# SSM kernel-generation prologue: range reduction in turns, step exponential and second factor moved from VectorE to GpSimd, ScalarE activations reordered

A Trainium2 kernel in raw Bass, reviewed for correctness before it was run.

## The reference

~~~python
import numpy as np
import jax
import jax.numpy as jnp
def _softmax(x, axis=-1):
    return jax.nn.softmax(x, axis=axis)
def _gelu(x):
    return jax.nn.gelu(x, approximate=True)
def _silu(x):
    return jax.nn.silu(x)
def _sigmoid(x):
    return jax.nn.sigmoid(x)
def _layernorm(x, axis=-1, eps=1e-05):
    m = jnp.mean(x, axis=axis, keepdims=True)
    v = jnp.var(x, axis=axis, keepdims=True)
    return (x - m) / jnp.sqrt(v + eps)
def _scatter_add(tgt, idx, src, axis=0):
    return tgt.at[idx].add(src)
def _segment_sum(src, seg, n):
    return jax.ops.segment_sum(src, seg, n)
kernel_name = 'mk_cond_resid_d2_seqx_r8_f7ff6c'
def setup_inputs(seed: int=0):
    np.random.seed(seed)
    _w = jnp.asarray
    def _rec_inputs():
        import jax
        import jax.numpy as jnp
        _rk = jax.random.key(seed)
        x = -0.0003929 + 0.9999 * jax.random.normal(jax.random.fold_in(_rk, 1), (128, 32, 512), jnp.float32)
        _lenS = 32 - jax.random.randint(jax.random.fold_in(_rk, 7), (128,), 0, max(1, 32 // 4) + 1, jnp.int32)
        _lenS2 = 32 - jax.random.randint(jax.random.fold_in(_rk, 8), (128,), 0, max(1, 32 // 4) + 1, jnp.int32)
        itok_B_78_3631 = jax.random.randint(jax.random.fold_in(_rk, 11), (128,), 78, 454, jnp.int32)
        itok_B_2_6 = jax.random.randint(jax.random.fold_in(_rk, 12), (128,), 2, 7, jnp.int32)
        return (x, itok_B_78_3631, itok_B_2_6)
    x, itok_B_78_3631, itok_B_2_6 = _rec_inputs()
    def _L0_cond_setup():
        import math
        import jax, jax.numpy as jnp
        import numpy as np
        B, H, N, L = (16, 32, 64, 512)
        DT_MIN, DT_MAX = (0.001, 0.1)
        def _get_kernel(log_dt, C, log_A_real, A_imag, length):
            dt = jnp.exp(log_dt)
            Cc = C[..., 0] + 1j * C[..., 1]
            A = -jnp.exp(log_A_real) + 1j * A_imag
            dtA = A * dt[:, None]
            Ct = Cc * (jnp.exp(dtA) - 1.0) / A
            P = dtA[:, :, None] * jnp.arange(length, dtype=jnp.float32)
            K = 2.0 * jnp.einsum('hn,hnl->hl', Ct, jnp.exp(P)).real
            return K
        key = jax.random.key(seed)
        ks = jax.random.split(key, 5)
        u = jax.random.normal(ks[0], (B, H, L), dtype=jnp.float32)
        log_dt = jax.random.uniform(ks[1], (H,), dtype=jnp.float32) * (math.log(DT_MAX) - math.log(DT_MIN)) + math.log(DT_MIN)
        C = jax.random.normal(ks[2], (H, N, 2), dtype=jnp.float32)
        log_A_real = jnp.log(0.5 * jnp.ones((H, N), dtype=jnp.float32))
        A_imag = math.pi * jnp.broadcast_to(jnp.arange(N, dtype=jnp.float32), (H, N))
        D = jax.random.normal(ks[3], (H,), dtype=jnp.float32)
        length = jax.random.randint(ks[4], (B,), 1, L + 1, dtype=jnp.int32)
        return {'u': u, 'log_dt': log_dt, 'C': C, 'log_A_real': log_A_real, 'A_imag': A_imag, 'D': D, 'length': length}
    _L0_cond_all = _L0_cond_setup()
    _L0_cond_in = {k: v for k, v in _L0_cond_all.items() if k in ('log_dt', 'C', 'log_A_real', 'A_imag', 'D')}
    del _L0_cond_all
    def _L1_cond_setup():
        import jax, jax.numpy as jnp
        import numpy as np
        B, N, H, F = (4, 64, 512, 1376)
        L, R, RANK = (1, 16, 16)
        SCALE = 0.5
        key = jax.random.key(seed)
        ks = jax.random.split(key, 12)
        nrm = lambda k, shape, fan: jax.random.normal(k, shape, jnp.float32) * fan ** (-0.5)
        inp = {'x': jax.random.normal(ks[0], (B, N, H), jnp.float32), 'W_gate': nrm(ks[1], (F, H), H), 'W_up': nrm(ks[2], (F, H), H), 'W_down': nrm(ks[3], (H, F), F), 'A_gate': nrm(ks[4], (L, R, RANK, H), H), 'B_gate': nrm(ks[5], (L, R, F, RANK), RANK), 'A_up': nrm(ks[6], (L, R, RANK, H), H), 'B_up': nrm(ks[7], (L, R, F, RANK), RANK), 'A_down': nrm(ks[8], (L, R, RANK, F), F), 'B_down': nrm(ks[9], (L, R, H, RANK), RANK), 'lora_indices': jax.random.randint(ks[10], (B,), 0, R), 'layer_idx': 0}
        return inp
    _L1_cond_all = _L1_cond_setup()
    _L1_cond_in = {k: v for k, v in _L1_cond_all.items() if k in ('W_gate', 'W_up', 'W_down', 'A_gate', 'B_gate', 'A_up', 'B_up', 'A_down', 'B_down')}
    del _L1_cond_all
    return {'x': x, 'itok_B_78_3631': itok_B_78_3631, 'itok_B_2_6': itok_B_2_6, 'L0_cond_log_dt': _L0_cond_in['log_dt'], 'L0_cond_C': _L0_cond_in['C'], 'L0_cond_log_A_real': _L0_cond_in['log_A_real'], 'L0_cond_A_imag': _L0_cond_in['A_imag'], 'L0_cond_D': _L0_cond_in['D'], 'L1_cond_W_gate': _L1_cond_in['W_gate'], 'L1_cond_W_up': _L1_cond_in['W_up'], 'L1_cond_W_down': _L1_cond_in['W_down'], 'L1_cond_A_gate': _L1_cond_in['A_gate'], 'L1_cond_B_gate': _L1_cond_in['B_gate'], 'L1_cond_A_up': _L1_cond_in['A_up'], 'L1_cond_B_up': _L1_cond_in['B_up'], 'L1_cond_A_down': _L1_cond_in['A_down'], 'L1_cond_B_down': _L1_cond_in['B_down']}
def reference(x, itok_B_78_3631, itok_B_2_6, L0_cond_log_dt, L0_cond_C, L0_cond_log_A_real, L0_cond_A_imag, L0_cond_D, L1_cond_W_gate, L1_cond_W_up, L1_cond_W_down, L1_cond_A_gate, L1_cond_B_gate, L1_cond_A_up, L1_cond_B_up, L1_cond_A_down, L1_cond_B_down):
    import jax
    import jax.numpy as jnp
    def _L0_cond_ref(u, log_dt, C, log_A_real, A_imag, D, length):
        import math
        import jax, jax.numpy as jnp
        import numpy as np
        B, H, N, L = (16, 32, 64, 512)
        DT_MIN, DT_MAX = (0.001, 0.1)
        def _get_kernel(log_dt, C, log_A_real, A_imag, length):
            dt = jnp.exp(log_dt)
            Cc = C[..., 0] + 1j * C[..., 1]
            A = -jnp.exp(log_A_real) + 1j * A_imag
            dtA = A * dt[:, None]
            Ct = Cc * (jnp.exp(dtA) - 1.0) / A
            P = dtA[:, :, None] * jnp.arange(length, dtype=jnp.float32)
            K = 2.0 * jnp.einsum('hn,hnl->hl', Ct, jnp.exp(P)).real
            return K
        Bq, Hq, Lq = u.shape
        K = _get_kernel(log_dt, C, log_A_real, A_imag, Lq)
        n = 2 * Lq
        kf = jnp.fft.rfft(K, n=n)
        uf = jnp.fft.rfft(u, n=n)
        y = jnp.fft.irfft(uf * kf[None], n=n)[..., :Lq]
        y = y + u * D[:, None]
        mask = (jnp.arange(Lq)[None, :] < length[:, None]).astype(u.dtype)
        return y * mask[:, None, :]
    def _L1_cond_ref(x, W_gate, W_up, W_down, A_gate, B_gate, A_up, B_up, A_down, B_down, lora_indices, layer_idx):
        import jax, jax.numpy as jnp
        import numpy as np
        B, N, H, F = (4, 64, 512, 1376)
        L, R, RANK = (1, 16, 16)
        SCALE = 0.5
        def lora_add(base, inp, A, B):
            Ab = A[layer_idx][lora_indices]
            Bb = B[layer_idx][lora_indices]
            t = jnp.einsum('bri,bni->bnr', Ab, inp)
            return base + jnp.einsum('bor,bnr->bno', Bb, t) * SCALE
        gate = lora_add(jnp.einsum('bnh,fh->bnf', x, W_gate), x, A_gate, B_gate)
        up = lora_add(jnp.einsum('bnh,fh->bnf', x, W_up), x, A_up, B_up)
        act = jax.nn.silu(gate) * up
        down = lora_add(jnp.einsum('bnf,hf->bnh', act, W_down), act, A_down, B_down)
        return down
    x = x + _L0_cond_ref(x, L0_cond_log_dt, L0_cond_C, L0_cond_log_A_real, L0_cond_A_imag, L0_cond_D, itok_B_78_3631)
    x = x + _L1_cond_ref(x, L1_cond_W_gate, L1_cond_W_up, L1_cond_W_down, L1_cond_A_gate, L1_cond_B_gate, L1_cond_A_up, L1_cond_B_up, L1_cond_A_down, L1_cond_B_down, itok_B_2_6, 0)
    return x
_drawn_inputs = setup_inputs
def setup_inputs(seed=0):
    import zlib
    import numpy as np
    out = dict(_drawn_inputs(seed))
    spreads = {'L0_cond_log_A_real': (-0.6931471824645996, 0.2)}
    factors = {}
    for name, (base, spread) in spreads.items():
        noise = np.random.default_rng([zlib.crc32(name.encode()), seed]).standard_normal(out[name].shape)
        drawn = base * np.exp(spread * noise) if base else spread * noise
        out[name] = jnp.asarray(drawn.astype(out[name].dtype))
    for name, factor in factors.items():
        out[name] = (out[name] * factor).astype(out[name].dtype)
    return out
~~~

## The kernel before

This version passed the check below.

Parts that the change does not touch are left out, as marked.

~~~python
from contextlib import ExitStack
import concourse.bass as bass
from concourse import mybir
F32 = mybir.dt.float32
F16 = mybir.dt.float16
I32 = mybir.dt.int32
ALU = mybir.AluOpType
ACT = mybir.ActivationFunctionType
P = 128
NB, NH, NL = 128, 32, 512
NST = 64
FF = 1376
R = 16
NAD = 16
KL = NL // P
FT = (FF + P - 1) // P
FLAST = FF - (FT - 1) * P
FH0 = 6 * P
FH1 = FF - FH0
FHS = [FH0, FH1]
CA, CC = 16, 32
KROW = NL + P
NW = 2 * KL * FF + FT * NL
WD0 = 2 * KL * FF
WCH = WD0 // NH
TB = 8
NT = NB // TB
TOK = TB * NH
Q = TOK // P
assert WD0 % NH == 0 and WCH <= NL
S_X, S_W, S_T, S_ACT, S_T2 = 8.0, 256.0, 4.0, 4.0, 2.0
G_SCALE = S_X * S_W
O_SCALE = S_ACT * S_W
assert S_T * S_W == 0.5 * G_SCALE and S_T2 * S_W == 0.5 * O_SCALE
TWO_PI = 6.283185307179586
PI_HI = 6.28125
PI_LO = TWO_PI - PI_HI
LN2 = 0.6931471805599453
LN2_HI = 0.693145751953125
LN2_LO = LN2 - LN2_HI
MAGIC = 12582912.0
EXP_C = [1 / 5040, 1 / 720, 1 / 120, 1 / 24, 1 / 6, 0.5, 1.0, 1.0]
NLA = 2 * KL * R * NAD // 4
NLB = FF // 2
OFF_B = 4 * NLA
OFF_AD = OFF_B + 8 * NLB
NLD = 4 * FT * R
OFF_BD = OFF_AD + 4 * NLD
def build(nc, xt, wall, lora, par, dvec, length, adapter, out):
    ctx = ExitStack()
    with ctx:
        def sb(name, shape, dt):
            return ctx.enter_context(nc.sbuf_tensor(name, shape, dt))
        def sem(name):
            return ctx.enter_context(nc.semaphore(name))
        krev = nc.dram_tensor("krev", [NH, KROW], F32, kind="Internal").ap()
        a_scr = nc.dram_tensor("a_scr", [NAD, P, 2, 2 * KL * R], F16, kind="Internal").ap()
        b_scr = nc.dram_tensor("b_scr", [NAD, 3, R, 2, FF], F16, kind="Internal").ap()
        ad_scr = nc.dram_tensor("ad_scr", [NAD, P, 2, FT * R], F16, kind="Internal").ap()
        bd_scr = nc.dram_tensor("bd_scr", [NAD, 2, R, 2, NL], F16, kind="Internal").ap()
# ... lines 61 to 89 left out
        pair_sel = sb("pair_sel", [P, 2], F32)
        half_pi = sb("half_pi", [P, 1], F32)
        adapter_sb = sb("adapter_sb", [1, NB], I32)
        wf = [w_hi[:, :].bitcast(F32), w_lo[:, :].bitcast(F32)]
        NE = CA + CC + 1
        NX = NH * NE
        def tmp(i, n0, shape):
# ... lines 97 to 102 left out
            return v
        theta = tmp(0, 0, [NH, NE])
        turns = tmp(0, NX, [NH, NE])
        sin_t = tmp(0, 2 * NX, [NH, NE])
        cos_t = tmp(0, 3 * NX, [NH, NE])
        mag_t = tmp(0, 4 * NX, [NH, NE])
        FAC1, STEP, FAC2 = slice(0, CA), CA, slice(CA + 1, NE)
        abs_t = tmp(1, 0, [NH, NE])
        fac2 = tmp(1, NX, [NH, CC])
        g1 = tmp(1, 2 * NX, [NH, CA])
        g2 = tmp(1, 2 * NX + NH * CA, [NH, CA])
        ksb = tmp(1, 2 * NX + 2 * NH * CA + NH * CC, [NH, CC])
        at1 = 2 * NX + 2 * NH * CA + 2 * NH * CC
        lags = wf[1][:, at1:at1 + NE]
        ioti = wf[1][:, at1 + 64:at1 + 64 + KL * NB]
        leni = wf[1][:, at1 + 64 + KL * NB:at1 + 64 + KL * NB + NB].bitcast(I32)
        lenf = wf[1][:, at1 + 64 + KL * NB + NB:at1 + 64 + KL * NB + 2 * NB]
        at1 += 64 + KL * NB + 2 * NB
        zrow = wf[1][0:NH, at1:at1 + P]
        onehot = wf[1][0:1, at1 + P:at1 + P + CA]
        dval = wf[1][0:1, at1 + P + CA:at1 + P + CA + NH]
        small0 = at1 + P + CA + NH
        s0 = [0]
        def col(n=NH):
            s0[0] += n
            assert small0 + s0[0] <= NW // 2
            return wf[1][:, small0 + s0[0] - n:small0 + s0[0]]
        params = col(5 * NH)
        ex_in = params[:, 0:2 * NH]
        a_im, c_re, c_im = [params[:, i * NH:(i + 1) * NH] for i in (2, 3, 4)]
        ex_k, ex_r, ex_p, ex_o = [col(2 * NH) for _ in range(4)]
        a_re, d_re, d_im, e_re, e_im, w_re, w_im, den, ct_re, ct_im, u1, u2, coef_p, coef_q = \
            [col() for _ in range(14)]
        ps = ctx.enter_context(nc.psum_tensor("ps", [P, 8, 512], F32))
        s_par = sem("s_par")
        s_x = sem("s_x")
        s_pool = sem("s_pool")
        s_v = sem("s_v")
        s_a = sem("s_a")
        s_k = sem("s_k")
        s_kd = sem("s_kd")
        assert FT % 2 == 1
        HB = 4
        HT = 8
        B_AT = (2, 4)
        AD_AT = 6
        SPLIT_AT = {2: (0, 1), 3: (2,), 4: (3, 4), 5: (5,), 6: (6,), 7: (7, 8), 8: (9,), 9: (10,)}
        BD_AT = (2, 6)
        assert NH // HT * 2 == 8
        s_s = [sem(f"s_s{i}") for i in range(HB)]
        s_r = sem("s_r")
# ... lines 154 to 160 left out
        s_ah0 = sem("s_ah0")
        s_al0 = sem("s_al0")
        s_as = sem("s_as")
        s_bi = [sem(f"s_bi{i}") for i in range(2)]
        s_bh = sem("s_bh")
        s_bl = sem("s_bl")
        s_bs = [sem(f"s_bs{i}") for i in range(2)]
        s_adi = sem("s_adi")
        s_adh = sem("s_adh")
        s_adl = sem("s_adl")
        s_ads = sem("s_ads")
        s_bdi = sem("s_bdi")
        s_bdh = sem("s_bdh")
        s_bdl = sem("s_bdl")
        s_bds = sem("s_bds")
        s_mag = sem("s_mag")
        s_ga = sem("s_ga")
        s_gb = [sem(f"s_gb{i}") for i in range(2)]
        s_gad = sem("s_gad")
        s_gbd = sem("s_gbd")
        s_xh = sem("s_xh")
        s_xl = sem("s_xl")
        s_ta = sem("s_ta")
        s_tt = sem("s_tt")
        s_tp = sem("s_tp")
        s_tm = sem("s_tm")
        s_sel = sem("s_sel")
        s_val = sem("s_val")
        s_t2h = sem("s_t2h")
        s_gu = sem("s_gu")
        s_sg = sem("s_sg")
# ... lines 192 to 204 left out
                eng.wait_ge(s, v)
        block = ctx.enter_context(nc.Block())
        NPAR = 4
        def parts(flat, n):
            return flat[:, 0:2 * n].bitcast(F32), flat[:, 2 * n:3 * n], flat[:, 3 * n:4 * n]
        def piece_a(i):
            return parts(up_lora[:, 2 * FF * i:2 * FF * (i + 1)], NLA)
        def piece_b(blk):
            return parts(up_lora[:, 2 * FF * blk:2 * FF * (blk + 1)], NLB)
        def piece_ad():
            return parts(ad_buf[:].rearrange("p b e k r -> p (b e k r)"), NLD)
        def piece_bd():
            return parts(down_lora[:, :], NL)
        V_STEP = {}
        V_KSB = [0]
        def vector_part_a(dve, v):
            n = [0]
            def step(ins, name=None):
                n[0] += 1
                ins.then_inc(s_v, 1)
                dve.wait_ge(s_v, n[0])
                if name:
                    V_STEP[name] = n[0]
            def exp_poly(x, k, r, p, o):
                step(v.tensor_scalar(k, x, 1 / LN2, -125.0, ALU.mult, ALU.max))
                step(v.tensor_scalar(k, k, 126.0, MAGIC, ALU.min, ALU.add))
                step(v.tensor_scalar(k, k, MAGIC, None, ALU.subtract))
                step(v.scalar_tensor_tensor(r, k, -LN2_HI, x, ALU.mult, ALU.add))
                step(v.scalar_tensor_tensor(r, k, -LN2_LO, r, ALU.mult, ALU.add))
                step(v.tensor_scalar(p, r, EXP_C[0], None, ALU.mult))
                for c in EXP_C[1:-1]:
                    step(v.scalar_tensor_tensor(p, p, c, r, ALU.add, ALU.mult))
                step(v.tensor_scalar(o.bitcast(I32), k, 127.0, 8388608.0, ALU.add, ALU.mult))
                step(v.scalar_tensor_tensor(o, p, 1.0, o, ALU.add, ALU.mult))
            def bc(x, m):
                return x.unsqueeze(2).to_broadcast([x.shape[0], NH, m])
            dve.wait_ge(s_par, 16 * NPAR)
            exp_poly(ex_in, ex_k, ex_r, ex_p, ex_o)
            dt = ex_o[:, 0:NH]
            step(v.tensor_scalar(a_re, ex_o[:, NH:2 * NH], -1.0, None, ALU.mult))
            step(v.tensor_tensor(d_re, a_re, dt, ALU.mult), "d_re")
            step(v.tensor_tensor(d_im, a_im, dt, ALU.mult))
            dve.wait_ge(s_pool, 13)
            lagb = lags.unsqueeze(1).to_broadcast([P, NH, NE])
            step(v.tensor_tensor(theta, bc(d_im, NE), lagb, ALU.mult))
            step(v.tensor_scalar(turns, theta, 1 / TWO_PI, MAGIC, ALU.mult, ALU.add))
            step(v.tensor_scalar(turns, turns, MAGIC, None, ALU.subtract))
            step(v.scalar_tensor_tensor(theta, turns, -PI_HI, theta, ALU.mult, ALU.add))
            step(v.scalar_tensor_tensor(theta, turns, -PI_LO, theta, ALU.mult, ALU.add))
            step(v.tensor_scalar(theta, theta, 3.1415925, -3.1415925, ALU.min, ALU.max), "theta")
            step(v.scalar_tensor_tensor(abs_t, theta, -1.0, theta, ALU.mult, ALU.max), "abs_theta")
            step(v.tensor_tensor(u1, a_re, a_re, ALU.mult))
            step(v.tensor_tensor(u2, a_im, a_im, ALU.mult))
            step(v.tensor_tensor(u1, u1, u2, ALU.add))
            step(v.reciprocal(den, u1))
            exp_poly(d_re, ex_k[:, 0:NH], ex_r[:, 0:NH], ex_p[:, 0:NH], ex_o[:, 0:NH])
            dve.wait_ge(s_a, 4)
            step(v.tensor_tensor(e_re, ex_o[:, 0:NH], cos_t[:, :, STEP], ALU.mult))
            step(v.tensor_tensor(e_im, ex_o[:, 0:NH], sin_t[:, :, STEP], ALU.mult))
            step(v.tensor_scalar(e_re, e_re, 1.0, None, ALU.subtract))
            step(v.tensor_tensor(u1, e_re, a_re, ALU.mult))
            step(v.tensor_tensor(u2, e_im, a_im, ALU.mult))
            step(v.tensor_tensor(u1, u1, u2, ALU.add))
            step(v.tensor_tensor(w_re, u1, den, ALU.mult))
            step(v.tensor_tensor(u1, e_im, a_re, ALU.mult))
            step(v.tensor_tensor(u2, e_re, a_im, ALU.mult))
            step(v.tensor_tensor(u1, u1, u2, ALU.subtract))
            step(v.tensor_tensor(w_im, u1, den, ALU.mult))
            step(v.tensor_tensor(u1, c_re, w_re, ALU.mult))
            step(v.tensor_tensor(u2, c_im, w_im, ALU.mult))
            step(v.tensor_tensor(ct_re, u1, u2, ALU.subtract))
            step(v.tensor_tensor(u1, c_re, w_im, ALU.mult))
            step(v.tensor_tensor(u2, c_im, w_re, ALU.mult))
            step(v.tensor_tensor(ct_im, u1, u2, ALU.add))
            top, low = slice(0, NST), slice(NST, 2 * NST)
            step(v.tensor_scalar(coef_p[top], ct_re[top], 2.0, None, ALU.mult))
            step(v.tensor_scalar(coef_p[low], ct_im[low], -2.0, None, ALU.mult))
            step(v.tensor_scalar(coef_q[top], ct_im[top], -2.0, None, ALU.mult))
            step(v.tensor_scalar(coef_q[low], ct_re[low], -2.0, None, ALU.mult))
            step(v.tensor_tensor(g1, bc(coef_p, CA), cos_t[:, :, FAC1], ALU.mult))
            step(v.tensor_tensor(g2, bc(coef_q, CA), sin_t[:, :, FAC1], ALU.mult))
            step(v.tensor_tensor(g1, g1, g2, ALU.add))
            step(v.tensor_tensor(g1, g1, mag_t[:, :, FAC1], ALU.mult))
            dve.wait_ge(s_a, 5)
            step(v.tensor_tensor(fac2, mag_t[:, :, FAC2], sin_t[:, :, FAC2], ALU.mult), "factors")
            step(v.tensor_copy(lenf, leni))
            step(v.tensor_tensor(mask, lenf.unsqueeze(1).to_broadcast([P, KL, NB]),
                                 ioti.rearrange("p (k b) -> p k b", k=KL), ALU.is_gt))
            step(v.memset(pair_sel[:], 0.0))
            for b in range(4):
                step(v.memset(pair_sel[32 * b:32 * b + 32, b % 2:b % 2 + 1], 1.0))
            dve.wait_ge(s_k, 1)
            step(v.tensor_copy(ksb[0:CA, 0:16].rearrange("p h c -> p (h c)"), ps[0:CA, 4, :]))
            V_KSB[0] = n[0]
        @block.vector
        def _(dve):
            v = nc.vector
            vector_part_a(dve, v)
            def head(h, j):
                dve.wait_ge(s_y, h + 1)
# ... lines 305 to 307 left out
                v.scalar_tensor_tensor(w_lo[:, bass.ds(h * WCH, WCH)], wring[:, j % HB, 0:WCH], S_W,
                                       w_hi[:, bass.ds(h * WCH, WCH)], ALU.mult, ALU.subtract).then_inc(s_wl, 1)
                xs = x1[:, :, bass.ds(h, 1), :].rearrange("p k a b -> p k (a b)")
                dve.wait_ge(s_ym, h + 1)
                v.tensor_tensor(xs, xs, ym[:, j % 2, :].rearrange("p (k b) -> p k b", k=KL),
                                ALU.add).then_inc(s_x1, 1)
            def piece_b_lo(g, blk):
                raw, hi, lo = piece_b(blk)
                dve.wait_ge(s_bh, g * 2 + blk + 1)
                v.scalar_tensor_tensor(lo, raw, S_W, hi, ALU.mult, ALU.subtract).then_inc(s_bl, 1)
            def piece_ad_lo(g):
                raw, hi, lo = piece_ad()
                dve.wait_ge(s_adh, g + 1)
                v.scalar_tensor_tensor(lo, raw, S_W, hi, ALU.mult, ALU.subtract).then_inc(s_adl, 1)
            dve.wait_ge(s_x, 16 * (NH // HB))
            with dve.Fori(0, NH // HT) as g:
# ... lines 324 to 330 left out
            def stage_lo(t, par):
                dve.wait_ge(s_xh, t + 1)
                for k in range(KL):
                    v.scalar_tensor_tensor(xstage[:, par, 1, k].rearrange("p b h -> p h b"),
                                           x1[:, k, :, bass.ds(t * TB, TB)], S_X,
                                           xstage[:, par, 0, k].rearrange("p b h -> p h b"),
                                           ALU.mult, ALU.subtract).then_inc(s_xl, 1)
            def lora_pairs(t):
                dve.wait_ge(s_ta, t + 1)
                for b in range(4):
                    rows = slice(32 * b, 32 * b + 32)
                    v.tensor_scalar(sel[rows].rearrange("p (q g) r -> p q (g r)", q=Q),
                                    ps[rows, 7, 0:Q * P].rearrange("p (q n) -> p q n", q=Q)
                                    [:, :, 2 * R * b:2 * R * b + 2 * R],
                                    S_T / G_SCALE, None, ALU.mult).then_inc(s_sel, 1)
                dve.wait_ge(s_sel, (t + 1) * 4)
                v.tensor_copy(val[:, :, 0, :], sel[:]).then_inc(s_val, 1)
                v.tensor_copy(val[:, :, 2, :], sel[:]).then_inc(s_val, 1)
                dve.wait_ge(s_val, t * 3 + 2)
                v.scalar_tensor_tensor(val[:, :, 1, :], sel[:], 1.0, val[:, :, 0, :], ALU.mult,
                                       ALU.subtract).then_inc(s_val, 1)
                dve.wait_ge(s_val, t * 3 + 3)
                wait(dve, s_tp, t)
                for j in range(2):
                    v.tensor_scalar(tt[:, :, j, :], val[:].rearrange("p n e r -> p n (e r)"),
                                    pair_sel[:, j:j + 1], None, ALU.mult).then_inc(s_tt, 1)
            def lora_down(t):
                dve.wait_ge(s_d, (t + 1) * FT)
                wait(dve, s_t2p, t)
                for b in range(4):
                    rows = slice(32 * b, 32 * b + 32)
                    v.tensor_scalar(t2[rows, :, 2 * R * b:2 * R * b + R], ps[rows, 4:6, R * b:R * b + R],
                                    S_T2 / O_SCALE, None, ALU.mult).then_inc(s_t2h, 1)
                dve.wait_ge(s_t2h, (t + 1) * 4)
                for b in range(4):
                    rows = slice(32 * b, 32 * b + 32)
                    v.scalar_tensor_tensor(t2[rows, :, 2 * R * b + R:2 * R * (b + 1)],
                                           ps[rows, 4:6, R * b:R * b + R], S_T2 / O_SCALE,
                                           t2[rows, :, 2 * R * b:2 * R * b + R],
                                           ALU.mult, ALU.subtract).then_inc(s_t2, 1)
            def down_turned(t):
                dve.wait_ge(s_t2p, t + 1)
# ... lines 373 to 375 left out
            def evacuate(t):
                dve.wait_ge(s_acc, t + 1)
                wait(dve, s_out, t * 16)
                v.tensor_scalar(out_sb[:, 1, :], ps[:, 3, :], 1 / O_SCALE, None, ALU.mult).then_inc(s_ev1, 1)
            def block_act(t, par, m):
                n = t * FT + m
                turn = (par + m) % 2
                rows = slice(0, min(P, FF - m * P))
                dve.wait_ge(s_sg, n + 1)
                v.scalar_tensor_tensor(af[rows, turn], ps[rows, turn, TOK:2 * TOK], S_ACT / G_SCALE,
                                       sg[rows, turn], ALU.mult, ALU.mult).then_inc(s_af, 1)
                dve.wait_ge(s_ah, n + 1)
                v.tensor_tensor(act_hl[rows, m, 1], af[rows, turn], act_hl[rows, m, 0],
                                ALU.subtract).then_inc(s_al, 1)
            def piece_bd_lo(i):
                raw, hi, lo = piece_bd()
                dve.wait_ge(s_bdh, i + 1)
                v.scalar_tensor_tensor(lo, raw, S_W, hi, ALU.mult, ALU.subtract).then_inc(s_bdl, 1)
            def down_lo(m):
                dve.wait_ge(s_wh, NH + m + 1)
                v.scalar_tensor_tensor(w_lo[:, WD0 + m * NL:WD0 + (m + 1) * NL], wring[:, m % HB, :], S_W,
                                       w_hi[:, WD0 + m * NL:WD0 + (m + 1) * NL], ALU.mult,
                                       ALU.subtract).then_inc(s_wl, 1)
            def tile(t, par, first, last):
                for m in range(FT):
                    block_act(t, par, m)
                    if first and m in BD_AT:
                        piece_bd_lo(BD_AT.index(m))
                    for d in SPLIT_AT.get(m, ()) if first else ():
                        down_lo(d)
                    if m == 0 and not first:
# ... lines 407 to 426 left out
        def _(act):
            s = nc.scalar
            def piece_a_hi(i):
                raw, hi, _ = piece_a(i)
                act.wait_ge(s_ai[i], 16)
                s.activation(hi, raw, ACT.Copy, scale=S_W).then_inc(s_ah0, 1)
                act.wait_ge(s_ah0, 2 * i + 1)
                s.activation(raw, raw, ACT.Copy, scale=S_W).then_inc(s_ah0, 1)
            def piece_b_hi(g, blk, first):
                raw, hi, _ = piece_b(blk)
                act.wait_ge(s_bi[blk], 16 * (g + 1))
                if not first:
                    act.wait_ge(s_bs[blk], 16 * 3 * g)
                s.activation(hi, raw, ACT.Copy, scale=S_W).then_inc(s_bh, 1)
            def piece_ad_hi(g, first):
                raw, hi, _ = piece_ad()
                act.wait_ge(s_adi, 16 * (g + 1))
                if not first:
                    act.wait_ge(s_ads, 16 * 2 * g)
                s.activation(hi, raw, ACT.Copy, scale=S_W).then_inc(s_adh, 1)
            top, low = slice(0, NST), slice(NST, 2 * NST)
            act.wait_ge(s_mag, 1)
            s.activation(mag_t, mag_t, ACT.Exp).then_inc(s_a, 1)
            act.wait_ge(s_v, V_STEP["theta"])
            s.activation(sin_t[:, :, 0:CA + 1], theta[:, :, 0:CA + 1], ACT.Sin).then_inc(s_a, 1)
            s.activation(sin_t[low, :, FAC2], theta[low, :, FAC2], ACT.Sin).then_inc(s_a, 1)
            act.wait_ge(s_v, V_STEP["abs_theta"])
            s.activation(cos_t[:, :, 0:CA + 1], abs_t[:, :, 0:CA + 1], ACT.Sin, bias=half_pi[:, 0:1],
                         scale=-1.0).then_inc(s_a, 1)
            s.activation(sin_t[top, :, FAC2], abs_t[top, :, FAC2], ACT.Sin, bias=half_pi[top, 0:1],
                         scale=-1.0).then_inc(s_a, 1)
            for i in range(4):
                piece_a_hi(i)
            def head(g, j, first):
                h = g * HT + j
                act.wait_ge(s_s[j % HB], 16 * (2 * g + j // HB + 1))
                if not first:
                    act.wait_ge(s_y, h - 1)
                s.activation(toep[:, j % 2, :], s_ring[:, j % HB, ::-1], ACT.Copy).then_inc(s_r, 1)
                act.wait_ge(s_w[j % HB], 16 * (2 * g + j // HB + 1))
                s.activation(w_hi[:, bass.ds(h * WCH, WCH)], wring[:, j % HB, 0:WCH], ACT.Copy, scale=S_W)\
                    .then_inc(s_wh, 1)
            def heads(g, first):
                for j in range(HT):
                    head(g, j, first and j < 2)
                    if j in B_AT:
                        piece_b_hi(g, B_AT.index(j), first)
                    if j == AD_AT:
                        piece_ad_hi(g, first)
            act.wait_ge(s_k, 1)
            s.activation(ksb[0:CA, 16:32].rearrange("p h c -> p (h c)"), ps[0:CA, 5, :], ACT.Copy).then_inc(s_a, 1)
            act.wait_ge(s_kd, 32)
            heads(0, True)
            with act.Fori(1, NH // HT) as g:
                heads(g, False)
            def stage_hi_first():
                for h0, h1 in ((0, NH - HT), (NH - HT, NH)):
                    act.wait_ge(s_x1, h1)
                    last = s.activation(xstage[:, 0, 0, :, :, h0:h1].rearrange("p k b h -> p k h b"),
                                        x1[:, :, h0:h1, 0:TB], ACT.Copy, scale=S_X)
                last.then_inc(s_xh, 1)
            def stage_hi(t, par):
                wait(act, s_acc, t - 1)
                s.activation(xstage[:, par, 0].rearrange("p k b h -> p k h b"),
                             x1[:, :, :, bass.ds(t * TB, TB)], ACT.Copy, scale=S_X).then_inc(s_xh, 1)
            def pairs_turned(t, par):
                act.wait_ge(s_tp, t + 1)
                wait(act, s_gu, (t - 1) * FT)
                s.activation(t_mov[0:3 * 2 * R, par].rearrange("p g q n -> p (g q n)"),
                             ps[0:3 * 2 * R, 6, 0:2 * P].bitcast(F16), ACT.Copy).then_inc(s_tm, 1)
            def evacuate(t):
                act.wait_ge(s_acc, t + 1)
                wait(act, s_out, t * 16)
                s.activation(out_sb[:, 0, :], ps[:, 2, :], ACT.Copy, scale=1 / O_SCALE).then_inc(s_ev0, 1)
            def block_act(t, par, m):
                n = t * FT + m
                turn = (par + m) % 2
                rows = slice(0, min(P, FF - m * P))
                act.wait_ge(s_gu, n + 1)
                wait(act, s_af, n - 1)
                s.activation(sg[rows, turn], ps[rows, turn, 0:TOK], ACT.Silu, scale=1 / G_SCALE).then_inc(s_sg, 1)
                act.wait_ge(s_af, n + 1)
                wait(act, s_d, n + 1 - FT)
                s.activation(act_hl[rows, m, 0], af[rows, turn], ACT.Copy).then_inc(s_ah, 1)
            def piece_bd_hi(i):
                raw, hi, _ = piece_bd()
                act.wait_ge(s_bdi, 16 * (i + 1))
                wait(act, s_bds, 16 * 4 * i)
                s.activation(hi, raw, ACT.Copy, scale=S_W).then_inc(s_bdh, 1)
            def down_hi(m):
                act.wait_ge(s_w[m % HB], 16 * (NH // HB + m // HB + 1))
                s.activation(w_hi[:, WD0 + m * NL:WD0 + (m + 1) * NL], wring[:, m % HB, :], ACT.Copy,
                             scale=S_W).then_inc(s_wh, 1)
            def tile(t, par, first, last):
                for m in range(FT):
                    block_act(t, par, m)
                    if first and m in BD_AT:
                        piece_bd_hi(BD_AT.index(m))
                    for d in SPLIT_AT.get(m, ()) if first else ():
                        down_hi(d)
                    if m == 2 and not first:
                        evacuate(t - 1)
                    if m == 3 and not last:
                        stage_hi(t + 1, 1 - par)
                    if m == 8 and not last:
                        pairs_turned(t + 1, 1 - par)
            stage_hi_first()
            pairs_turned(0, 0)
            tile(0, 0, True, False)
            with act.Fori(0, (NT - 2) // 2) as g:
                tile(g * 2 + 1, 1, False, False)
                tile(g * 2 + 2, 0, False, False)
            tile(NT - 1, 1, False, True)
            evacuate(NT - 1)
        @block.tensor
        def _(pe):
            mm = nc.tensor.matmul
            pe.wait_ge(s_v, V_STEP["factors"])
            for h in range(NH):
                c0 = CC * (h % 16)
                mm(ps[0:CA, 4 + h // 16, c0:c0 + CC], g1[:, h, :], fac2[:, h, :],
                   start=(h % 16 == 0), stop=False, skip_group_check=True)
            for i in range(2):
                last = mm(ps[0:CA, 4 + i, CC - 1::CC], onehot, dval[:, 16 * i:16 * i + 16],
                          start=False, stop=True, skip_group_check=True)
            last.then_inc(s_k, 1)
            def head(h, j, first):
                pe.wait_ge(s_r, h + 1)
                if not first:
                    pe.wait_ge(s_ym, h - 1)
                for lk in range(KL):
                    for mk in range(lk + 1):
                        last = mm(ps[:, j % 2, lk * P:(lk + 1) * P], toep[:, j % 2, (lk - mk) * P:(lk - mk + 1) * P],
                                  x1[:, mk, bass.ds(h, 1), :].rearrange("p a b -> p (a b)"),
                                  start=(mk == 0), stop=(mk == lk))
                last.then_inc(s_y, 1)
            pe.wait_ge(s_x, 16 * (NH // HB))
            for j in range(HB):
                head(j, j, j < 2)
            with pe.Fori(1, NH // HB) as g:
                for j in range(HB):
                    head(g * HB + j, j, False)
            def lora_a(t, par):
                if not (isinstance(t, int) and t == 0):
                    pe.wait_ge(s_xl, (t + 1) * KL)
                pe.wait_ge(s_ga, 16 * TB * (t + 1))
                wait(pe, s_tt, t * 2)
                if isinstance(t, int) and t == 0:
                    pe.wait_ge(s_wl, NH)
                for q in range(Q):
                    for k in range(KL):
                        if isinstance(t, int) and t == 0:
                            pe.wait_ge(s_xl, k + 1)
                        for xe, ae in ((0, 0), (0, 1), (1, 0)):
                            last = mm(ps[:, 7, q * P:(q + 1) * P],
# ... lines 582 to 585 left out
            def turn_pairs(t):
                pe.wait_ge(s_tt, (t + 1) * 2)
                wait(pe, s_t2a, t - 1)
                for g in range(2):
                    for q in range(Q):
                        last = nc.tensor.transpose(ps[0:3 * 2 * R, 6, (g * Q + q) * 64:(g * Q + q) * 64 + 64].bitcast(F16),
                                                   tt[:, q * 2 + g].rearrange("p j n -> p (j n)"), ident[:])
                last.then_inc(s_tp, 1)
            def gate_up(t, par, m, between=None):
                n = t * FT + m
                turn = (par + m) % 2
                f = min(P, FF - m * P)
                wait(pe, s_af, n - 1)
                if m * P == 0:
                    pe.wait_ge(s_gb[0], 16 * TB * (t + 1))
                if m * P == FH0:
                    pe.wait_ge(s_gb[1], 16 * TB * (t + 1))
                half = 1 if m * P >= FH0 else 0
                fo = m * P - half * FH0
                for g in range(2):
# ... lines 606 to 612 left out
                    if m == 0 and g == 0:
                        if between is not None:
                            between()
                        pe.wait_ge(s_tm, t + 1)
                    for j in range(4):
                        last = mm(ps[0:f, turn, g * TOK + 64 * j:g * TOK + 64 * j + 64],
# ... lines 619 to 622 left out
            def down(t, m):
                kf = min(P, FF - m * P)
                pe.wait_ge(s_al, t * FT + m + 1)
                if isinstance(t, int) and t == 0:
                    pe.wait_ge(s_wl, NH + m + 1)
                if m == 0:
                    pe.wait_ge(s_gad, 16 * TB * (t + 1))
                    wait(pe, s_ev0, t)
                    wait(pe, s_ev1, t)
                    wait(pe, s_t2, t * 4)
                for q in range(Q):
                    w = slice(WD0 + m * NL, WD0 + (m + 1) * NL)
# ... lines 635 to 641 left out
            def turn_down(t):
                pe.wait_ge(s_t2, (t + 1) * 4)
                wait(pe, s_tm, t + 1)
                for q in range(Q):
                    last = nc.tensor.transpose(ps[:, 6, q * 64:q * 64 + 64].bitcast(F16), t2[:, q, :], ident[:])
                last.then_inc(s_t2p, 1)
            def finish(t, par):
                pe.wait_ge(s_t2a, t + 1)
                pe.wait_ge(s_gbd, 16 * TB * (t + 1))
                for q in range(Q):
                    for e in range(2):
# ... lines 653 to 675 left out
            DOWN_AT = {4: (0, 1, 2), 5: (3, 4), 6: (5,), 7: (6,), 8: (7,), 9: (8,), 10: (9,)}
# ... lines 677 to 686 left out
        def _(sp):
            sp.dma_start(params, par).then_inc(s_par, 16)
            sp.dma_start(dval, dvec.unsqueeze(0)).then_inc(s_par, 16)
            sp.dma_start(leni, length.partition_broadcast(P)).then_inc(s_par, 16)
            sp.dma_start(adapter_sb[:], adapter).then_inc(s_par, 16)
# ... lines 692 to 764 left out
            adapters = indices(0)
            sp.wait_ge(s_v, V_KSB[0])
            sp.wait_ge(s_a, 6)
            sp.dma_start(krev[:, 0:NL].rearrange("h (a c) -> a h c", a=CA), ksb[0:CA]).then_inc(s_kd, 16)
            sp.wait_ge(s_as, 16 * 8)
            for blk in range(2):
# ... lines 771 to 779 left out
            def fetch_b(t, idx, half, prev):
                if prev:
                    sp.wait_ge(s_gu, (t - 1) * FT + (FH0 // P if half == 0 else FT))
                f0 = FH0 * half
                for j, a in enumerate(idx):
# ... lines 785 to 843 left out
        def _(pool):
            g = nc.gpsimd
            g.memset(zrow, 0.0).then_inc(s_pool, 1)
            g.iota(lags[:, 0:CA], [[-CC, CA]], base=CC * (CA - 1), channel_multiplier=0,
                   allow_small_or_imprecise_dtypes=True).then_inc(s_pool, 1)
            g.iota(lags[:, FAC2], [[-1, CC]], base=CC - 1, channel_multiplier=0,
                   allow_small_or_imprecise_dtypes=True).then_inc(s_pool, 1)
            g.memset(lags[:, STEP:STEP + 1], 1.0).then_inc(s_pool, 1)
            g.iota(ioti.rearrange("p (k b) -> p k b", k=KL), [[P, KL], [0, NB]], base=0, channel_multiplier=1,
                   allow_small_or_imprecise_dtypes=True).then_inc(s_pool, 1)
            g.memset(onehot, 0.0).then_inc(s_pool, 1)
            g.memset(ident[:], 0.0).then_inc(s_pool, 1)
            g.memset(ident_x[:], 0.0).then_inc(s_pool, 1)
            g.memset(tt[:], 0.0).then_inc(s_pool, 1)
            g.memset(t2[:], 0.0).then_inc(s_pool, 1)
            pool.wait_ge(s_pool, 10)
            g.memset(onehot[:, CA - 1:CA], 1.0).then_inc(s_pool, 1)
            for m, v in ((ident, 1.0), (ident_x, O_SCALE / S_X)):
                g.affine_select(out=m[:], in_=m[:], compare_op=ALU.not_equal, fill=v, base=0,
                                pattern=[[-1, P]], channel_multiplier=1).then_inc(s_pool, 1)
            g.memset(half_pi[:], TWO_PI / 4).then_inc(s_pool, 1)
            pool.wait_ge(s_v, V_STEP["d_re"])
            g.tensor_tensor(mag_t, d_re.unsqueeze(2).to_broadcast([P, NH, NE]),
                            lags.unsqueeze(1).to_broadcast([P, NH, NE]), ALU.mult).then_inc(s_mag, 1)
            for i in range(4):
                raw, hi, lo = piece_a(i)
                pool.wait_ge(s_ah0, 2 * (i + 1))
                g.tensor_tensor(lo, raw, hi, ALU.subtract).then_inc(s_al0, 1)
            pool.wait_ge(s_y, NH)
            for i in range(2):
                wait(pool, s_bds, 16 * 4 * i)
                pool.dma_start(piece_bd()[0], lora[:, OFF_BD + i * NL:OFF_BD + (i + 1) * NL]).then_inc(s_bdi, 16)
                pool.wait_ge(s_bdl, i + 1)
                _, hi, lo = piece_bd()
                for d in range(2):
                    for e, src in enumerate((hi, lo)):
                        pool.dma_start(bd_scr[8 * i:8 * i + 8, d, :, e, :], src).then_inc(s_bds, 16)
def kernel(x, itok_B_78_3631, itok_B_2_6, L0_cond_log_dt, L0_cond_C, L0_cond_log_A_real, L0_cond_A_imag, L0_cond_D,
           L1_cond_W_gate, L1_cond_W_up, L1_cond_W_down, L1_cond_A_gate, L1_cond_B_gate, L1_cond_A_up,
# ... lines 883 to 905 left out
    c = arr(L0_cond_C)
    par = [np.broadcast_to(arr(L0_cond_log_dt), (NST, NH)), arr(L0_cond_log_A_real).T, arr(L0_cond_A_imag).T,
           c[:, :, 0].T, c[:, :, 1].T]
    par = np.tile(np.concatenate(par, axis=1), (2, 1))
    ins = {
        "xt": xt, "wall": wall, "lora": np.concatenate(parts, axis=1),
        "par": par, "dvec": arr(L0_cond_D),
# ... lines 913 to 916 left out
    for name, a in ins.items():
        a = np.ascontiguousarray(a)
        arrays[name] = a
        aps[name] = nc.dram_tensor(name, a.shape, mybir.dt.from_np(a.dtype), kind="ExternalInput").ap()
    y = nc.dram_tensor("y", (NB * NH, NL), F32, kind="ExternalOutput").ap()
# ... lines 922 to 925 left out
~~~

## The change

The change shortens the VectorE chain that builds the state-space convolution kernel. Angles are kept in turns, so one add of `MAGIC` and one fused subtraction reduce them, and the factor `-TURN` is folded into the scale of the Sin activations. The polynomial exponential of `d_re` and the product `fac2` move to GpSimd under a new counting semaphore `s_g`. ScalarE runs its Sin activations as soon as the angles are ready and takes the Exp of `mag_t` last.

~~~diff
--- before.py
+++ after.py
@@ -32,10 +32,9 @@
 G_SCALE = S_X * S_W
 O_SCALE = S_ACT * S_W
 assert S_T * S_W == 0.5 * G_SCALE and S_T2 * S_W == 0.5 * O_SCALE
 TWO_PI = 6.283185307179586
-PI_HI = 6.28125
-PI_LO = TWO_PI - PI_HI
+TURN = 6.283185
 LN2 = 0.6931471805599453
 LN2_HI = 0.693145751953125
 LN2_LO = LN2 - LN2_HI
 MAGIC = 12582912.0
@@ -130,8 +129,9 @@
         params = col(5 * NH)
         ex_in = params[:, 0:2 * NH]
         a_im, c_re, c_im = [params[:, i * NH:(i + 1) * NH] for i in (2, 3, 4)]
         ex_k, ex_r, ex_p, ex_o = [col(2 * NH) for _ in range(4)]
+        eg_k, eg_r, eg_p, eg_u, eg_o, t_im = [col() for _ in range(6)]
         a_re, d_re, d_im, e_re, e_im, w_re, w_im, den, ct_re, ct_im, u1, u2, coef_p, coef_q = \
             [col() for _ in range(14)]
         ps = ctx.enter_context(nc.psum_tensor("ps", [P, 8, 512], F32))
         s_par = sem("s_par")
@@ -172,9 +172,9 @@
         s_bdi = sem("s_bdi")
         s_bdh = sem("s_bdh")
         s_bdl = sem("s_bdl")
         s_bds = sem("s_bds")
-        s_mag = sem("s_mag")
+        s_g = sem("s_g")
         s_ga = sem("s_ga")
         s_gb = [sem(f"s_gb{i}") for i in range(2)]
         s_gad = sem("s_gad")
         s_gbd = sem("s_gbd")
@@ -216,8 +216,9 @@
         def piece_bd():
             return parts(down_lora[:, :], NL)
         V_STEP = {}
         V_KSB = [0]
+        G_STEP = {"exp": 22, "mag": 23, "fac2": 24}
         def vector_part_a(dve, v):
             n = [0]
             def step(ins, name=None):
                 n[0] += 1
@@ -243,25 +244,27 @@
             dt = ex_o[:, 0:NH]
             step(v.tensor_scalar(a_re, ex_o[:, NH:2 * NH], -1.0, None, ALU.mult))
             step(v.tensor_tensor(d_re, a_re, dt, ALU.mult), "d_re")
             step(v.tensor_tensor(d_im, a_im, dt, ALU.mult))
+            step(v.tensor_scalar(t_im, d_im, 1 / TWO_PI, None, ALU.mult))
             dve.wait_ge(s_pool, 13)
             lagb = lags.unsqueeze(1).to_broadcast([P, NH, NE])
-            step(v.tensor_tensor(theta, bc(d_im, NE), lagb, ALU.mult))
-            step(v.tensor_scalar(turns, theta, 1 / TWO_PI, MAGIC, ALU.mult, ALU.add))
-            step(v.tensor_scalar(turns, turns, MAGIC, None, ALU.subtract))
-            step(v.scalar_tensor_tensor(theta, turns, -PI_HI, theta, ALU.mult, ALU.add))
-            step(v.scalar_tensor_tensor(theta, turns, -PI_LO, theta, ALU.mult, ALU.add))
-            step(v.tensor_scalar(theta, theta, 3.1415925, -3.1415925, ALU.min, ALU.max), "theta")
-            step(v.scalar_tensor_tensor(abs_t, theta, -1.0, theta, ALU.mult, ALU.max), "abs_theta")
+            step(v.tensor_tensor(theta, bc(t_im, NE), lagb, ALU.mult))
+            step(v.tensor_scalar(turns, theta, MAGIC, None, ALU.add))
+            step(v.scalar_tensor_tensor(theta, turns, MAGIC, theta, ALU.subtract, ALU.subtract), "theta")
+            top, low = slice(0, NST), slice(NST, 2 * NST)
+            step(v.scalar_tensor_tensor(abs_t[:, :, 0:CA + 1], theta[:, :, 0:CA + 1], -1.0, theta[:, :, 0:CA + 1],
+                                        ALU.mult, ALU.max), "abs_1")
+            step(v.scalar_tensor_tensor(abs_t[top, :, FAC2], theta[top, :, FAC2], -1.0, theta[top, :, FAC2],
+                                        ALU.mult, ALU.max), "abs_2")
             step(v.tensor_tensor(u1, a_re, a_re, ALU.mult))
             step(v.tensor_tensor(u2, a_im, a_im, ALU.mult))
             step(v.tensor_tensor(u1, u1, u2, ALU.add))
             step(v.reciprocal(den, u1))
-            exp_poly(d_re, ex_k[:, 0:NH], ex_r[:, 0:NH], ex_p[:, 0:NH], ex_o[:, 0:NH])
-            dve.wait_ge(s_a, 4)
-            step(v.tensor_tensor(e_re, ex_o[:, 0:NH], cos_t[:, :, STEP], ALU.mult))
-            step(v.tensor_tensor(e_im, ex_o[:, 0:NH], sin_t[:, :, STEP], ALU.mult))
+            dve.wait_ge(s_a, 2)
+            dve.wait_ge(s_g, G_STEP["exp"])
+            step(v.tensor_tensor(e_re, eg_o, cos_t[:, :, STEP], ALU.mult))
+            step(v.tensor_tensor(e_im, eg_o, sin_t[:, :, STEP], ALU.mult))
             step(v.tensor_scalar(e_re, e_re, 1.0, None, ALU.subtract))
             step(v.tensor_tensor(u1, e_re, a_re, ALU.mult))
             step(v.tensor_tensor(u2, e_im, a_im, ALU.mult))
             step(v.tensor_tensor(u1, u1, u2, ALU.add))
@@ -275,19 +278,17 @@
             step(v.tensor_tensor(ct_re, u1, u2, ALU.subtract))
             step(v.tensor_tensor(u1, c_re, w_im, ALU.mult))
             step(v.tensor_tensor(u2, c_im, w_re, ALU.mult))
             step(v.tensor_tensor(ct_im, u1, u2, ALU.add))
-            top, low = slice(0, NST), slice(NST, 2 * NST)
             step(v.tensor_scalar(coef_p[top], ct_re[top], 2.0, None, ALU.mult))
             step(v.tensor_scalar(coef_p[low], ct_im[low], -2.0, None, ALU.mult))
             step(v.tensor_scalar(coef_q[top], ct_im[top], -2.0, None, ALU.mult))
             step(v.tensor_scalar(coef_q[low], ct_re[low], -2.0, None, ALU.mult))
             step(v.tensor_tensor(g1, bc(coef_p, CA), cos_t[:, :, FAC1], ALU.mult))
             step(v.tensor_tensor(g2, bc(coef_q, CA), sin_t[:, :, FAC1], ALU.mult))
             step(v.tensor_tensor(g1, g1, g2, ALU.add))
-            step(v.tensor_tensor(g1, g1, mag_t[:, :, FAC1], ALU.mult))
             dve.wait_ge(s_a, 5)
-            step(v.tensor_tensor(fac2, mag_t[:, :, FAC2], sin_t[:, :, FAC2], ALU.mult), "factors")
+            step(v.tensor_tensor(g1, g1, mag_t[:, :, FAC1], ALU.mult), "factors")
             step(v.tensor_copy(lenf, leni))
             step(v.tensor_tensor(mask, lenf.unsqueeze(1).to_broadcast([P, KL, NB]),
                                  ioti.rearrange("p (k b) -> p k b", k=KL), ALU.is_gt))
             step(v.memset(pair_sel[:], 0.0))
@@ -444,18 +445,19 @@
                 if not first:
                     act.wait_ge(s_ads, 16 * 2 * g)
                 s.activation(hi, raw, ACT.Copy, scale=S_W).then_inc(s_adh, 1)
             top, low = slice(0, NST), slice(NST, 2 * NST)
-            act.wait_ge(s_mag, 1)
+            act.wait_ge(s_v, V_STEP["theta"])
+            s.activation(sin_t[:, :, 0:CA + 1], theta[:, :, 0:CA + 1], ACT.Sin, scale=-TURN).then_inc(s_a, 1)
+            act.wait_ge(s_v, V_STEP["abs_1"])
+            s.activation(cos_t[:, :, 0:CA + 1], abs_t[:, :, 0:CA + 1], ACT.Sin, bias=half_pi[:, 0:1],
+                         scale=-TURN).then_inc(s_a, 1)
+            s.activation(sin_t[low, :, FAC2], theta[low, :, FAC2], ACT.Sin, scale=-TURN).then_inc(s_a, 1)
+            act.wait_ge(s_v, V_STEP["abs_2"])
+            s.activation(sin_t[top, :, FAC2], abs_t[top, :, FAC2], ACT.Sin, bias=half_pi[top, 0:1],
+                         scale=-TURN).then_inc(s_a, 1)
+            act.wait_ge(s_g, G_STEP["mag"])
             s.activation(mag_t, mag_t, ACT.Exp).then_inc(s_a, 1)
-            act.wait_ge(s_v, V_STEP["theta"])
-            s.activation(sin_t[:, :, 0:CA + 1], theta[:, :, 0:CA + 1], ACT.Sin).then_inc(s_a, 1)
-            s.activation(sin_t[low, :, FAC2], theta[low, :, FAC2], ACT.Sin).then_inc(s_a, 1)
-            act.wait_ge(s_v, V_STEP["abs_theta"])
-            s.activation(cos_t[:, :, 0:CA + 1], abs_t[:, :, 0:CA + 1], ACT.Sin, bias=half_pi[:, 0:1],
-                         scale=-1.0).then_inc(s_a, 1)
-            s.activation(sin_t[top, :, FAC2], abs_t[top, :, FAC2], ACT.Sin, bias=half_pi[top, 0:1],
-                         scale=-1.0).then_inc(s_a, 1)
             for i in range(4):
                 piece_a_hi(i)
             def head(g, j, first):
                 h = g * HT + j
@@ -541,8 +543,9 @@
         @block.tensor
         def _(pe):
             mm = nc.tensor.matmul
             pe.wait_ge(s_v, V_STEP["factors"])
+            pe.wait_ge(s_g, G_STEP["fac2"])
             for h in range(NH):
                 c0 = CC * (h % 16)
                 mm(ps[0:CA, 4 + h // 16, c0:c0 + CC], g1[:, h, :], fac2[:, h, :],
                    start=(h % 16 == 0), stop=False, skip_group_check=True)
@@ -861,11 +864,31 @@
             for m, v in ((ident, 1.0), (ident_x, O_SCALE / S_X)):
                 g.affine_select(out=m[:], in_=m[:], compare_op=ALU.not_equal, fill=v, base=0,
                                 pattern=[[-1, P]], channel_multiplier=1).then_inc(s_pool, 1)
             g.memset(half_pi[:], TWO_PI / 4).then_inc(s_pool, 1)
+            steps = [0]
+            def step(ins):
+                steps[0] += 1
+                ins.then_inc(s_g, 1)
+                pool.wait_ge(s_g, steps[0])
             pool.wait_ge(s_v, V_STEP["d_re"])
-            g.tensor_tensor(mag_t, d_re.unsqueeze(2).to_broadcast([P, NH, NE]),
-                            lags.unsqueeze(1).to_broadcast([P, NH, NE]), ALU.mult).then_inc(s_mag, 1)
+            step(g.tensor_scalar(eg_k, d_re, 1 / LN2, -125.0, ALU.mult, ALU.max))
+            step(g.tensor_scalar(eg_k, eg_k, 126.0, MAGIC, ALU.min, ALU.add))
+            step(g.tensor_scalar(eg_k, eg_k, MAGIC, None, ALU.subtract))
+            for part in (LN2_HI, LN2_LO):
+                step(g.tensor_scalar(eg_u, eg_k, -part, None, ALU.mult))
+                step(g.tensor_tensor(eg_r, eg_u, d_re if part == LN2_HI else eg_r, ALU.add))
+            step(g.tensor_scalar(eg_p, eg_r, EXP_C[0], EXP_C[1], ALU.mult, ALU.add))
+            for c in EXP_C[2:]:
+                step(g.tensor_tensor(eg_p, eg_p, eg_r, ALU.mult))
+                step(g.tensor_scalar(eg_p, eg_p, c, None, ALU.add))
+            step(g.tensor_scalar(eg_o.bitcast(I32), eg_k, 127.0, 8388608.0, ALU.add, ALU.mult))
+            step(g.tensor_tensor(eg_o, eg_p, eg_o, ALU.mult))
+            assert steps[0] == G_STEP["exp"], steps
+            step(g.tensor_tensor(mag_t, d_re.unsqueeze(2).to_broadcast([P, NH, NE]),
+                                 lags.unsqueeze(1).to_broadcast([P, NH, NE]), ALU.mult))
+            pool.wait_ge(s_a, 5)
+            step(g.tensor_tensor(fac2, mag_t[:, :, FAC2], sin_t[:, :, FAC2], ALU.mult))
             for i in range(4):
                 raw, hi, lo = piece_a(i)
                 pool.wait_ge(s_ah0, 2 * (i + 1))
                 g.tensor_tensor(lo, raw, hi, ALU.subtract).then_inc(s_al0, 1)
~~~

## The check

The check is the build for the chip, then a run in the instruction-level simulator with its race detector on. The run must end, and the outputs must be finite and agree with the reference within bounds. The ways it can end:

A. it passes
B. a data race: two accesses to the same memory (SBUF, PSUM or DRAM) that nothing orders, a PSUM bank conflict among them
C. a semaphore race: a wait that different increments can meet, or an increment or clear that is not ordered with a wait and can change what the wait sees
D. deadlock or hang: instructions wait on each other for ever, whether the build finds the cycle, the simulator stops, or the run times out
E. NaN or inf turns up in an output or on the way
F. wrong values: finite, but they differ from the reference by more than the check allows
G. a read of memory that was never written or still holds another tile's data, or an access out of bounds
H. the build refuses the kernel: no space, an operand or instruction that the hardware rules do not allow, or a check of the builder such as low-precision accumulation
I. the chip stops the program with an error

## The review, before the run

**Ordering of the constants that GpSimd prepares.** This is the riskiest area, because the change removes ScalarE's first wait, `act.wait_ge(s_mag, 1)`. That wait was met by a Pool instruction issued after every setup memset, so it covered all of them. ScalarE now starts with `act.wait_ge(s_v, V_STEP["theta"])` and reaches Pool's work only through VectorE's `dve.wait_ge(s_pool, 13)`.

Counting the `s_pool` increments:
- `zrow` 1, two iotas 2–3, `lags` STEP 4, `ioti` 5.
- `onehot` 6, `ident` 7, `ident_x` 8, `tt` 9, `t2` 10.
- `onehot` last column 11, two `affine_select` 12–13.
- `g.memset(half_pi[:], TWO_PI / 4)` 14.

A wait for 13 does not cover the fourteenth increment. The cos activation reads `bias=half_pi[:, 0:1]` after only `V_STEP["theta"]` and `V_STEP["abs_1"]`. The FAC2 activation on the top half reads `half_pi[top, 0:1]` after `V_STEP["abs_2"]`.

Other paths from the memset to these reads:
- VectorE's `dve.wait_ge(s_g, G_STEP["exp"])` comes after the abs steps, and behind `s_a` 2, which the cos itself raises.
- ScalarE's own `act.wait_ge(s_g, G_STEP["mag"])` comes after all four Sin activations.
- SP's parameter loads open its block, so `s_par` carries nothing from Pool.

No path remains. In time the small memset very probably lands before several wide VectorE steps finish, so the values would be right. The accesses are still an unordered Pool write and ScalarE read of `half_pi`.

**`s_g` counts.** Three steps for k, four for r, one first polynomial step, six coefficients at two steps each, and two closing steps give 22. `mag_t` is 23 and `fac2` is 24. All match `G_STEP`. Each Pool step waits for its own completion, so the dependent chain across Q7 cores is covered.

**`s_a` counts.** The new order is sin 1, cos 2, sin low 3, sin top 4, Exp 5, `ksb` 6. VectorE waits 2 before using STEP columns, then 5 before `mag_t`. Pool waits 5 before `fac2`. SP's wait for 6 still means the `ksb` copy. ScalarE alone increments this semaphore, in order.

**`mag_t`, `fac2`, `eg_o`.** Pool writes `mag_t` at 23, ScalarE exponentiates after that wait, and both readers wait `s_a` 5. PE waits `G_STEP["fac2"]` as well as `factors`. VectorE reads `eg_o` after 22. Reuse of `w_hi` and `w_lo` follows `s_k`, which PE raises after both waits. Safe.

**Deadlock.** Pool needs `d_re`. ScalarE needs theta, the abs steps and `s_g` 23. VectorE needs `s_a` 2 and `s_g` 22. Pool then needs `s_a` 5. There is no cycle, and `piece_a_hi` follows Exp on ScalarE as Pool expects.

**Space.** `small0` is 7216. The columns are 160 + 256 + 192 + 448 = 1056, ending at 8272, within `NW // 2` = 8320.

**Numerics.** `(turns - MAGIC) - theta` is minus the fraction, and the scale `-TURN` restores the sign. The largest Sin argument is 0.5 × 6.283185 = 3.1415925, below π. The cosine argument lies between about -π/2 and π/2. The extra rounding of `t_im` is about 6e-8 relative, so phase error grows only where the decay is already strong. The Pool Horner form ends in 1 + r and is multiplied by 2^k. `abs_t` is written exactly where it is read.

**Build rules.** The Pool operands are all SBUF. The int32 view of `eg_o` receives integers exact in fp32, as the VectorE version did. No refusal is expected.

The place that deserves the least trust is ScalarE's read of `half_pi` under a chain that stops at `s_pool` 13.

Chances: A 9%, B 82%, C 1%, D 1%, E 1%, F 2%, G 2%, H 2%, I 0%.

Forecast: B

## The result

The version failed with a data race.

~~~text
RaceCondition: Single-core race (core 0)
READ(half_pi) without proper synchronization with prior op WRITE(half_pi) which is Pool instruction #19, but this READ is only synchronized with Pool instructions through #18.
Prior Instruction I-5280 :  PL Memset out=[dt.float32@half_pi_set:[[1, 128], [1, 1]]] mode=Const constant=1070141403  update:S[s_pool]++1
Current Instruction I-866 : ACT Activation wait:S[s_v]>=22 out=[dt.float32@w_hi_set+4704:[[8320, 128], [49, 32], [1, 17]]] in=[dt.float32@w_lo_set:[[8320, 128], [49, 32], [1, 17]], dt.float32@half_pi_set:[[1, 128], [1, 1]], -6.283185, 0] func=ActivationFunctionType.Sin  update:S[s_a]++1
~~~

## The repair

A later version passed the same check. Against the failing version:

~~~diff
--- before.py
+++ after.py
@@ -440,18 +440,19 @@
                     act.wait_ge(s_bs[blk], 16 * 3 * g)
                 s.activation(hi, raw, ACT.Copy, scale=S_W).then_inc(s_bh, 1)
             def piece_ad_hi(g, first):
                 raw, hi, _ = piece_ad()
                 act.wait_ge(s_adi, 16 * (g + 1))
                 if not first:
                     act.wait_ge(s_ads, 16 * 2 * g)
                 s.activation(hi, raw, ACT.Copy, scale=S_W).then_inc(s_adh, 1)
             top, low = slice(0, NST), slice(NST, 2 * NST)
+            act.wait_ge(s_pool, 14)
             act.wait_ge(s_v, V_STEP["theta"])
             s.activation(sin_t[:, :, 0:CA + 1], theta[:, :, 0:CA + 1], ACT.Sin, scale=-TURN).then_inc(s_a, 1)
             act.wait_ge(s_v, V_STEP["abs_1"])
             s.activation(cos_t[:, :, 0:CA + 1], abs_t[:, :, 0:CA + 1], ACT.Sin, bias=half_pi[:, 0:1],
                          scale=-TURN).then_inc(s_a, 1)
             s.activation(sin_t[low, :, FAC2], theta[low, :, FAC2], ACT.Sin, scale=-TURN).then_inc(s_a, 1)
             act.wait_ge(s_v, V_STEP["abs_2"])
             s.activation(sin_t[top, :, FAC2], abs_t[top, :, FAC2], ACT.Sin, bias=half_pi[top, 0:1],
                          scale=-TURN).then_inc(s_a, 1)
~~~

## Why

**The fault.** GpSimd fills the bias column with `g.memset(half_pi[:], TWO_PI / 4).then_inc(s_pool, 1)`. ScalarE reads it in the cos activation with `bias=half_pi[:, 0:1]`, and again in the top-half FAC2 activation with `bias=half_pi[top, 0:1]`. In the failing version nothing orders the write before these reads.

**The count.** The Pool block raises `s_pool` fourteen times:
- `zrow` 1, two iotas 2 and 3, the STEP column 4, `ioti` 5;
- `onehot`, `ident`, `ident_x`, `tt`, `t2` 6 to 10;
- the last `onehot` column 11, two `affine_select` 12 and 13, `half_pi` 14.

VectorE waits `dve.wait_ge(s_pool, 13)`, which stops one increment short of `half_pi`.

Up to its four Sin activations, ScalarE gets its knowledge of Pool only through VectorE. The first exponential takes 14 `s_v` steps, then `a_re`, `d_re`, `d_im` and `t_im` are 15 to 18, `theta` and `turns` 19 and 20, the reduced `theta` 21 and `abs_1` 22. The tool's current instruction waits `S[s_v]>=22`, writes at offset 4704 of `w_hi` and has scale -6.283185. Since `cos_t` starts at 3 × 32 × 49 = 4704, it is the cos activation.

The tool's prior instruction is a Pool memset of `half_pi` with constant 1070141403, the bit pattern of π/2 in float32. The message says the read is synchronised through Pool instruction #18 and the write is #19. That is the one-step gap between counts 13 and 14. The waits on `s_g` do not help: VectorE's comes after `abs_1`, and ScalarE's `act.wait_ge(s_g, G_STEP["mag"])` comes after all four Sin activations.

**Why the version before passed.** ScalarE began with `act.wait_ge(s_mag, 1)`. The Pool instruction that raised `s_mag` came after the `half_pi` memset in the same queue, so that wait covered the memset too. The wait named `mag_t`, yet it also protected `half_pi`. The change moved the Exp, with its wait, to the end of the sequence, and the second protection left the front with it.

**The repair.** It is one added line, `act.wait_ge(s_pool, 14)`, ahead of the first Sin activation. All fourteen increments are in the Pool block, so a value of 14 requires every one of them, the memset's included. Both reads of `half_pi` come later in ScalarE's program, so both are covered.

This is a cure: it orders the write before the reads through the writer's own completion. It adds no cycle, because Pool reaches 14 before its first wait on another engine, `pool.wait_ge(s_v, V_STEP["d_re"])`. The repaired version passed the same check, and no other line differs in the repair shown.

Raising VectorE's wait from 13 to 14 should order the same pair through `s_v`, but it was not run.

**What is not settled.** The tool reported the cos read; whether it would also have named the top-half FAC2 read was not run. No run shows output values of the failing version without the race detector.

## On a chip

The skill's architecture overview says that engines run as independent processors joined only by semaphores, so on a chip the cos and half of the FAC2 values could be computed from whatever bytes `half_pi` held before. By the code this is unlikely, since VectorE runs several wide steps between the `s_pool` wait and `abs_1` while the memset writes one column per partition. No chip run is shown.

## The review in hindsight

The review was right in both letter and cause. The deciding step was to ask what the removed `act.wait_ge(s_mag, 1)` had covered besides `mag_t`, then to number the `s_pool` increments to 14 and compare that with the wait for 13. It then closed the other paths, noting that both `s_g` waits come too late and that `s_par` carries nothing from Pool. It also kept likely timing apart from ordering: it judged that the values would probably be right and still forecast a race.

Its remaining counts agree with the run where the tool shows them: the partition row of 8320 elements and the single missing Pool instruction. No real flaw shows in it.

## What to carry to other kernels

When a wait is removed or moved later, list everything that came before the increment it waited for on the producing engine, not only the buffer the wait was named after. A wait on a late instruction can also protect earlier constants, such as a bias column. Number the setup increments one by one and compare the last one a reader needs with the wait value on every path to that reader. A write that would nearly always land in time is still a race if nothing orders it before the read.
